# A change to a kernel

A Trainium2 kernel in raw Bass. Each change is traced through the code before it is run; then its result is given, and at the end why.

## The inputs

From the reference program:

~~~python
kernel_name = 'mk_prb_d2_jaxref_r8_0aa1d8'
~~~

The reference program's inputs, by name, type and shape:

~~~text
L0_attn_hidden_states: float32 [4, 1024, 256]
L0_attn_attention_mask: int32 [2, 512]
L0_attn_ln_g: float32 [256]
L0_attn_ln_b: float32 [256]
L0_attn_Wq: float32 [256, 256]
L0_attn_bq: float32 [256]
L0_attn_Wqa: float32 [256, 256]
L0_attn_bqa: float32 [256]
L0_attn_Wk: float32 [256, 256]
L0_attn_bk: float32 [256]
L0_attn_Wka: float32 [256, 256]
L0_attn_bka: float32 [256]
L0_attn_Wv: float32 [256, 256]
L0_attn_bv: float32 [256]
L0_ffn_lut: float32 [16]
L0_ffn_gate_idx: int32 [688, 256]
L0_ffn_up_idx: int32 [688, 256]
L0_ffn_down_idx: int32 [256, 688]
L1_attn_w_qkv: float32 [768, 256]
L1_attn_b_qkv: float32 [768]
L1_attn_w_o: float32 [256, 256]
L1_attn_b_o: float32 [256]
L1_ffn_gate_weight: float32 [8, 256]
L1_ffn_gate_w: float32 [8, 176, 256]
L1_ffn_up_w: float32 [8, 176, 256]
L1_ffn_down_w: float32 [8, 256, 176]
L1_ffn_sh_gate_w: float32 [352, 256]
L1_ffn_sh_up_w: float32 [352, 256]
L1_ffn_sh_down_w: float32 [256, 352]
~~~

## The kernel

This version passes the check below. Parts that the changes do not touch are left out, as marked.

~~~python
from contextlib import ExitStack
import concourse.bass as bass
from concourse import mybir
F32 = mybir.dt.float32
F32R = mybir.dt.float32r
BF16 = mybir.dt.bfloat16
I32 = mybir.dt.int32
ALU = mybir.AluOpType
ACT = mybir.ActivationFunctionType
AX = mybir.AxisListType
P = 128
B, S, D = 4, 1024, 256
# ... lines 13 to 16 left out
NT = B * S // P
# ... lines 18 to 27 left out
H, HD = 16, D // 16
# ... lines 29 to 33 left out
PART = 3
VW = 32
LANE = 32
def wait(eng, sem, value):
    if not isinstance(value, int) or value > 0:
        eng.wait_ge(sem, value)
# ... lines 40 to 65 left out
def build(nc, a, out, stop_after=None):
    with ExitStack() as whole:
        def persistent(name, shape, dt, ctx=whole):
            return ctx.enter_context(nc.sbuf_tensor(name, shape, dt))
        def sem(name):
            return whole.enter_context(nc.semaphore(name))
# ... lines 72 to 78 left out
        pair = persistent("stat_work", [P, 4, NT], F32)
# ... lines 80 to 91 left out
        if stop_after in (0, 1):
            block = whole.enter_context(nc.Block())
            @block.sync
            def _(sp):
                sp.dma_start(out.rearrange("b (n p) d -> p (b n) d", p=P), x_sb[:]).then_inc(stored, 16)
                sp.wait_ge(stored, 16)
def prepare_and_run_layer0(nc, a, scope, sem, x_sb, ident, mean, var, rstd, shift, stat_raw, eps_col, x_loaded):
    def sb(name, shape, dt, ctx=scope):
        return ctx.enter_context(nc.sbuf_tensor(name, shape, dt))
# ... lines 101 to 113 left out
    with ExitStack() as ctx:
# ... lines 115 to 140 left out
        def _(sp):
# ... lines 142 to 150 left out
        def _(act):
# ... lines 152 to 170 left out
        def _(pool):
# ... lines 172 to 177 left out
        def _(dve):
# ... lines 179 to 226 left out
        def _(pe):
            pe.wait_ge(w_loaded, 5 * 16)
            pe.wait_ge(small_loaded, 8 * 16)
            for i in (WQ, WK, WV):
                for c in range(KD):
                    for k in range(KD):
                        ins = pe.matmul(pb_bias[:, i * KD + c:i * KD + c + 1], w_raw[:, i, k, c * P:(c + 1) * P],
# ... lines 234 to 249 left out
def run_layer0(nc, scope, sem, x_sb, ident, rstd, shift, rstd_h, shift_h, ones, bias, w_hi, w_lo, f_hi, f_lo,
               gate_up, down):
    def sb(name, shape, dt=F32):
        return scope.enter_context(nc.sbuf_tensor(name, shape, dt))
# ... lines 254 to 260 left out
    ps = scope.enter_context(nc.psum_tensor("ps0", [P, 8, 512], F32))
# ... lines 262 to 280 left out
    def _(pe):
        def transposes(m, first=False):
            for t in range(2 * KD):
# ... lines 284 to 287 left out
                for j in range(TT):
                    ins = pe.transpose(ring[:, t, j * P:(j + 1) * P], tok[:, j, k * P:(k + 1) * P], ident[:])
                ins.then_inc(xt_ps, 1)
        def projection(i, first, hi, lo):
            for c in range(KD):
                for k in range(KD):
                    o = slice(c * P, (c + 1) * P)
                    ins = split3(pe, proj[:, c, :], w_hi[:, i, k, o], w_lo[:, i, k, o], hi[:, first + k, :],
                                 lo[:, first + k, :], k == 0, k == KD - 1)
                ins.then_inc(proj_ps, 1)
        def gate_and_up(n, c):
# ... lines 299 to 302 left out
            for w in range(2):
                for k in range(KD):
                    ins = split3(pe, ring[0:F0C[c], r + w, :], gate_up(f_hi, w, k, c), gate_up(f_lo, w, k, c),
                                 xt_hi[:, k, :], xt_lo[:, k, :], k == 0, k == KD - 1)
                ins.then_inc(gu_ps, 1)
        def down_chunk(n, c):
# ... lines 309 to 312 left out
            for j in range(TT):
# ... lines 314 to 319 left out
                ins = pe.matmul(acc[:, j, :], hid_hi[f, c % 2, t], down(f_lo, c), start=False, stop=False,
# ... lines 321 to 323 left out
        def body(n, u, last):
            wait(pe, xt_hi_ok, n * 4 + 4)
            wait(pe, xt_lo_ok, n * 4 + 4)
            wait(pe, attn_ok, n * KD)
            projection(WQ, KD, xt_hi, xt_lo)
            gate_and_up(n, 0)
            gate_and_up(n, 1)
            wait(pe, chi_ok, n * 2 * KD + KD)
            wait(pe, clo_ok, n * 2 * KD + KD)
            projection(WQA, 0, c_hi, c_lo)
            gate_and_up(n, 2)
            wait(pe, exp_ok, n * 2 * KD + KD)
            projection(WK, KD, xt_hi, xt_lo)
            down_chunk(n, 0)
            gate_and_up(n, 3)
            down_chunk(n, 1)
            gate_and_up(n, 4)
            down_chunk(n, 2)
            wait(pe, chi_ok, n * 2 * KD + 2 * KD)
            wait(pe, clo_ok, n * 2 * KD + 2 * KD)
            projection(WKA, 0, c_hi, c_lo)
            gate_and_up(n, 5)
            down_chunk(n, 3)
            wait(pe, exp_ok, n * 2 * KD + 2 * KD)
            projection(WV, KD, xt_hi, xt_lo)
            if not last:
                transposes(n + 1)
            down_chunk(n, 4)
            down_chunk(n, 5)
            wait(pe, attn_ok, n * KD + KD)
            for j in range(TT):
                for k in range(KD):
                    ins = pe.matmul(acc[:, j, k * P:(k + 1) * P], mixed[:, k, j * P:(j + 1) * P], ident[:],
                                    start=False, stop=(k == KD - 1 and j % 2 == 1), skip_group_check=True)
                if j % 2:
                    ins.then_inc(acc_ps, 1)
        steps(pe, body)
    @block.scalar
    def _(act):
# ... lines 363 to 368 left out
        def transposed(m):
            for t in range(2 * KD):
                wait(act, xt_ps, m * 4 + t + 1)
                act.activation(xt_hi[:, t, :], ring[:, t, :], ACT.Copy).then_inc(xt_hi_ok, 1)
# ... lines 373 to 378 left out
        def hidden_high(n, c):
# ... lines 380 to 383 left out
            act.activation(hid_hi[f, c % 2, :], hid[f, c % 2, :], ACT.Copy).then_inc(hid_hi_ok, 1)
        def exponentials(n, which, i):
            for c in range(KD):
                wait(act, proj_ps, n * 5 * KD + (3 * KD if which else KD) + c + 1)
                act.activation(e_sb[:, c, :], proj[:, c, :], ACT.Exp, scale=SCALE0,
                               bias=bias[:, i, c:c + 1]).then_inc(exp_ok, 1)
        twice_normalised(0)
        transposed(0)
        def body(n, u, last):
            for c in range(KD):
                wait(act, proj_ps, n * 5 * KD + c + 1)
                act.activation(q_sb[:, c, :], proj[:, c, :], ACT.Identity, bias=bias[:, WQ, c:c + 1]).then_inc(q_ok, 1)
            if not last:
                twice_normalised(n + 1)
            silu_of(n, 0)
            silu_of(n, 1)
            hidden_high(n, 0)
            hidden_high(n, 1)
            exponentials(n, 0, WQA)
            silu_of(n, 2)
            hidden_high(n, 2)
            silu_of(n, 3)
            silu_of(n, 4)
            hidden_high(n, 3)
            for c in range(KD):
                wait(act, mixed_ok, n * KD + c + 1)
                act.activation(c_hi[:, c, :], mixed[:, c, :], ACT.Copy).then_inc(chi_ok, 1)
            hidden_high(n, 4)
            exponentials(n, 1, WKA)
            silu_of(n, 5)
            hidden_high(n, 5)
            if not last:
                transposed(n + 1)
        steps(act, body)
    @block.gpsimd
    def _(pool):
        def hidden_low(n, c):
            wait(pool, hid_hi_ok, n * C0 + c + 1)
            f = slice(0, F0C[c])
            pool.tensor_tensor(hid_lo[f, c % 2, :], hid[f, c % 2, :], hid_hi[f, c % 2, :],
                               ALU.subtract).then_inc(hid_lo_ok, 1)
        def body(n, u, last):
            hidden_low(n, 0)
            hidden_low(n, 1)
            for c in range(KD):
                wait(pool, exp_ok, n * 2 * KD + c + 1)
                pool.tensor_tensor(q_sb[:, c, :], q_sb[:, c, :], e_sb[:, c, :], ALU.mult).then_inc(times_ok, 1)
            hidden_low(n, 2)
            hidden_low(n, 3)
            hidden_low(n, 4)
            for c in range(KD):
                wait(pool, exp_ok, n * 2 * KD + KD + c + 1)
                pool.tensor_tensor(q_sb[:, c, :], mixed[:, c, :], e_sb[:, c, :], ALU.mult).then_inc(times_ok, 1)
            hidden_low(n, 5)
        steps(pool, body)
    @block.vector
    def _(dve):
# ... lines 441 to 446 left out
        def transposed_low(m):
            for t in range(2 * KD):
                wait(dve, xt_hi_ok, m * 4 + t + 1)
                dve.tensor_tensor(xt_lo[:, t, :], ring[:, t, :], xt_hi[:, t, :], ALU.subtract).then_inc(xt_lo_ok, 1)
# ... lines 451 to 477 left out
        def body(n, u, last):
# ... lines 479 to 481 left out
            for c in range(KD):
                wait(dve, chi_ok, n * 2 * KD + c + 1)
                dve.tensor_tensor(c_lo[:, c, :], q_sb[:, c, :], c_hi[:, c, :], ALU.subtract).then_inc(clo_ok, 1)
# ... lines 485 to 500 left out
            for c in range(KD):
                wait(dve, chi_ok, n * 2 * KD + KD + c + 1)
                dve.tensor_tensor(c_lo[:, c, :], mixed[:, c, :], c_hi[:, c, :], ALU.subtract).then_inc(clo_ok, 1)
# ... lines 504 to 541 left out
def load_layer1(nc, a, ctx, sem, x_sb, mean, var, rstd, shift, stat_raw, eps_col, gu_hi, gu_lo, dn_hi, dn_lo, qkv_hi,
# ... lines 543 to 550 left out
        sem(n) for n in names.split())
# ... lines 552 to 557 left out
    def _(sp):
        sp.dma_start(qkv[:], a["w_qkv"].rearrange("(k p) o -> p k o", p=P)).then_inc(qkv_loaded, 16)
        sp.dma_start(rt[:], a["router"].rearrange("(k p) o -> p k o", p=P)).then_inc(qkv_loaded, 16)
        for w, (routed_w, shared_w) in enumerate((("gate_w", "sh_gate"), ("up_w", "sh_up"))):
            for k in range(KD):
# ... lines 563 to 565 left out
                sp.dma_start(gu[:, w, k, shared], a[shared_w][rows, :]).then_inc(gu_loaded, 16)
    @block.scalar
    def _(act):
# ... lines 569 to 579 left out
        act.activation(qkv_hi[:], qkv[:], ACT.Copy).then_inc(hi_ok, 1)
        act.activation(rt_hi[:], rt[:], ACT.Copy).then_inc(hi_ok, 1)
        wait(act, gu_loaded, 8 * 16)
        for w in range(2):
            for k in range(KD):
                act.activation(gu_hi[:, w, k, :], gu[:, w, k, :], ACT.Copy).then_inc(hi_ok, 1)
        wait(act, dn_loaded, (1 + C1 - CX) * 16)
        for h in range(2):
            c = slice(h * C1 // 2, (h + 1) * C1 // 2)
            act.activation(dn_hi[:, c, :], dn[:, c, :], ACT.Copy).then_inc(hi_ok, 1)
# ... lines 590 to 593 left out
    def _(pool):
# ... lines 595 to 612 left out
        pool.tensor_tensor(gu_lo[:, 1, 1, :], gu[:, 1, 1, :], gu_hi[:, 1, 1, :], ALU.subtract).then_inc(lo_pool, 1)
        wait(pool, hi_ok, 8)
        c = slice(C1 // 2, C1)
        pool.tensor_tensor(dn_lo[:, c, :], dn[:, c, :], dn_hi[:, c, :], ALU.subtract).then_inc(lo_pool, 1)
        wait(pool, lo_pool, 2)
    @block.vector
    def _(dve):
        stats_of(dve)
        wait(dve, hi_ok, 1)
        dve.tensor_tensor(qkv_lo[:], qkv[:], qkv_hi[:], ALU.subtract).then_inc(lo_dve, 1)
        wait(dve, hi_ok, 2)
        dve.tensor_tensor(rt_lo[:], rt[:], rt_hi[:], ALU.subtract).then_inc(lo_dve, 1)
        for i, (w, k) in enumerate(((0, 0), (0, 1), (1, 0))):
            wait(dve, hi_ok, 3 + i)
            dve.tensor_tensor(gu_lo[:, w, k, :], gu[:, w, k, :], gu_hi[:, w, k, :], ALU.subtract).then_inc(lo_dve, 1)
        wait(dve, hi_ok, 7)
        c = slice(0, C1 // 2)
        dve.tensor_tensor(dn_lo[:, c, :], dn[:, c, :], dn_hi[:, c, :], ALU.subtract).then_inc(lo_dve, 1)
# ... lines 631 to 637 left out
def layer1_steps(nc, scope, sem, x_sb, ident, rstd, shift, scratch, gu_hi, gu_lo, dn_hi, dn_lo, qkv_hi, qkv_lo,
                 rt_hi, rt_lo, expert_of, before8, before4, w_parts, bv_row, bo_row, qk_bias):
    def sb(name, shape, dt=F32):
        return scope.enter_context(nc.sbuf_tensor(name, shape, dt, side="right"))
# ... lines 642 to 655 left out
    ps = scope.enter_context(nc.psum_tensor("ps1", [P, 8, 512], F32))
# ... lines 657 to 663 left out
    (xtok, xt_ps, xt_hi_ok, xt_lo_ok, logits_ok, route, exp_ok, w_ready, turned_ps, w_turned_ok, qk_ps, part1, rest_ok, part2,
     part3, v_ps, v_ok, gu_ps, silu_ok, prod_ok, spread_ps, weighted_ok, hid_hi_ok, hid_lo_ok, down_ok,
     x2_ok, out_ok, ones_ok, ident_bf_ok) = (sem(n) for n in names)
# ... lines 667 to 671 left out
    def steps(eng, body):
# ... lines 673 to 676 left out
        body(NB - 1, (NB - 1) % 2, True)
# ... lines 678 to 684 left out
    def _(pe):
        def transposes(m, k):
# ... lines 687 to 692 left out
            for j in range(TT):
                ins = pe.transpose(misc[:, j * P:(j + 1) * P], x_tok[:, j, k * P:(k + 1) * P], ident[:])
            ins.then_inc(xt_ps, 1)
        def router(m, par):
            wait(pe, xt_hi_ok, m * KD + KD)
            wait(pe, xt_lo_ok, m * KD + KD)
            for j in range(TT):
                t = slice(j * P, (j + 1) * P)
                for k in range(KD):
# ... lines 702 to 705 left out
                    ins = pe.matmul(logits[:, j, :], xt_hi[:, par, k, t], rt_lo[:, k, :], start=False,
                                    stop=(k == KD - 1), skip_group_check=True)
            ins.then_inc(logits_ok, 1)
        def gate_and_up(n, par, i):
# ... lines 710 to 713 left out
            elif i == 1:
# ... lines 715 to 718 left out
            for w in range(2):
                for k in range(KD):
                    ins = split3(pe, ring[0:F1C[c], r + w, :], gu_hi[:, w, k, f], gu_lo[:, w, k, f],
                                 xt_hi[:, par, k, :], xt_lo[:, par, k, :], k == 0, k == KD - 1)
                ins.then_inc(gu_ps, 1)
# ... lines 724 to 728 left out
        def down_chunk(n, i):
# ... lines 730 to 735 left out
            for j in range(TT):
# ... lines 737 to 741 left out
                ins = pe.matmul(acc[:, j, :], hid_hi[f, i % 2, t], dn_lo[f, c, :], start=False, stop=(i == C1 - 1),
                                skip_group_check=True)
            ins.then_inc(down_ok, 1)
# ... lines 745 to 748 left out
        def body(n, par, last):
            wait(pe, silu_ok, n * C1)
            wait(pe, prod_ok, n * C1)
            for c in range(NQK):
                o = slice(c * P, (c + 1) * P)
                for k in range(KD):
                    ins = split3(pe, ring[:, c, :], qkv_hi[:, k, o], qkv_lo[:, k, o], xt_hi[:, par, k, :],
                                 xt_lo[:, par, k, :], k == 0, k == KD - 1)
                ins.then_inc(qk_ps, 1)
            for h in range(2):
                wait(pe, rest_ok, n * NQK + h + 1)
                o = slice(2 * D, 3 * D)
                for jj in range(2):
                    j = 2 * h + jj
                    t, dst = slice(j * P, (j + 1) * P), ring[:, h, jj * D:(jj + 1) * D]
                    for k in range(KD):
                        pe.matmul(dst, xt_hi[:, par, k, t], qkv_hi[:, k, o], start=(jj == 0 and k == 0), stop=False,
                                  skip_group_check=True)
                        pe.matmul(dst, xt_lo[:, par, k, t], qkv_hi[:, k, o], start=False, stop=False,
                                  skip_group_check=True)
                        ins = pe.matmul(dst, xt_hi[:, par, k, t], qkv_lo[:, k, o], start=False, stop=(k == KD - 1),
                                        skip_group_check=True)
                ins.then_inc(v_ps, 1)
            for i in range(C1):
                gate_and_up(n, par, i)
                if i == C1 - CX:
                    wait(pe, w_ready, n + 1)
                    for j in range(TT):
                        ins = pe.transpose(turned[:, j * P:(j + 1) * P], w_parts[:, j, :], ident_bf[:])
                    ins.then_inc(turned_ps, 1)
                if i >= 2:
                    down_chunk(n, i - 2)
                if ORDER1[i] < CX:
                    spread_weights(n, ORDER1[i])
                if i in TURN_AT and not last:
                    transposes(n + 1, TURN_AT.index(i))
            down_chunk(n, C1 - 2)
            if not last:
                router(n + 1, 1 - par)
            down_chunk(n, C1 - 1)
        steps(pe, body)
    @block.scalar
    def _(act):
        def transposed(m, par, k):
            wait(act, xt_ps, m * KD + k + 1)
            act.activation(xt_hi[:, par, k, :], misc, ACT.Copy).then_inc(xt_hi_ok, 1)
# ... lines 795 to 798 left out
        def second_part(n, c):
            wait(act, rest_ok, n * NQK + c + 1)
            act.activation(parts[:, c, 1, :], rest[:, c, :], ACT.Copy).then_inc(part2, 1)
# ... lines 802 to 811 left out
        def hidden_high(n, i):
# ... lines 813 to 818 left out
            act.activation(hid_hi[f, i % 2, :], hid[f, i % 2, :], ACT.Copy).then_inc(hid_hi_ok, 1)
        for k in range(KD):
            transposed(0, 0, k)
        def body(n, par, last):
            first_part(n, 0)
            first_part(n, 1)
            for c in range(2, NQK):
                second_part(n, c - 2)
                first_part(n, c)
            second_part(n, NQK - 2)
            second_part(n, NQK - 1)
            wait(act, route, n + 1)
            act.activation(score[:], logit[:], ACT.Exp).then_inc(exp_ok, 1)
            silu_of(n, 0)
            for i in range(1, C1):
                silu_of(n, i)
                hidden_high(n, i - 1)
                if i - 1 in TURN_AT and not last:
                    transposed(n + 1, 1 - par, TURN_AT.index(i - 1))
            hidden_high(n, C1 - 1)
        steps(act, body)
    @block.gpsimd
    def _(pool):
        pool.memset(v_sb[:], 0.0).then_inc(ones_ok, 1)
        wait(pool, ones_ok, 1)
        pool.memset(v_sb[:, :, :, HD:HD + 1], 1.0).then_inc(ones_ok, 1)
        wait(pool, ones_ok, 2)
        def hidden_low(n, i):
            wait(pool, hid_hi_ok, n * C1 + i + 1)
            f = slice(0, F1C[ORDER1[i]])
            pool.tensor_tensor(hid_lo[f, i % 2, :], hid[f, i % 2, :], hid_hi[f, i % 2, :],
                               ALU.subtract).then_inc(hid_lo_ok, 1)
        def body(n, par, last):
            for c in range(NQK):
                wait(pool, part2, n * NQK + c + 1)
                pool.tensor_tensor(parts[:, c, 2, :], rest[:, c, :], parts[:, c, 1, :],
                                   ALU.subtract).then_inc(part3, 1)
            for i in range(C1):
                hidden_low(n, i)
            for h in range(TT // 2):
                wait(pool, x2_ok, n * 2 + h + 1)
                t = bass.ds(n * TT + 2 * h, 2)
                pool.tensor_tensor(x_sb[:, t, :], x_sb[:, t, :],
                                   bo_row[:].rearrange("p (o d) -> p o d", o=1).broadcast_to([P, 2, D]),
                                   ALU.add).then_inc(out_ok, 1)
        steps(pool, body)
        wait(pool, out_ok, 2 * NB)
    @block.sync
    def _(sp):
        def store(b, u, base):
            for c in range(NQK):
                wait(sp, part3, base * NQK + c + 1)
# ... lines 871 to 873 left out
                sp.dma_start(dst.rearrange("b r p t -> p (b r) t"), parts[:, c, :, :]).then_inc(parts_out[c], 16)
            wait(sp, v_ok, base * 2 + 2)
            sp.dma_start(scratch["v"][bass.ds(base * TT, TT), :, :].rearrange("n p f -> p n f"),
                         v_sb[:].rearrange("p n h w -> p n (h w)")).then_inc(v_out, 16)
        with sp.Fori(0, B) as b:
            for u in range(S // BLK):
                store(b, u, b * (S // BLK) + u)
        wait(sp, v_out, NB * 16)
        for p in parts_out:
            wait(sp, p, NB * 16)
    @block.vector
    def _(dve):
        wait(dve, ones_ok, 2)
# ... lines 887 to 893 left out
        def transposed_low(m, par, k):
            wait(dve, xt_hi_ok, m * KD + k + 1)
            dve.tensor_tensor(xt_lo[:, par, k, :], misc, xt_hi[:, par, k, :], ALU.subtract).then_inc(xt_lo_ok, 1)
# ... lines 897 to 906 left out
        def ranks(chain, out_rank, values, before, n, g):
# ... lines 908 to 915 left out
            chain(dve.tensor_reduce(out_rank[:], ab, AX.X, ALU.add))
# ... lines 917 to 919 left out
        def chain_of(n):
            def chain(ins, needed=True):
                ins.then_inc(chained, 1)
# ... lines 923 to 928 left out
        def route_groups(n):
            chain = chain_of(n)
            wait(dve, exp_ok, n + 1)
            chain(dve.tensor_reduce(total[:], score[:], AX.X, ALU.add))
# ... lines 933 to 945 left out
        def route_weights(n):
# ... lines 947 to 949 left out
            for r in range(PART):
                part = w_parts[:, :, r * LANE:r * LANE + NX]
                if r < PART - 1:
                    chain(dve.tensor_copy(part, w_rest[:]))
                    chain(dve.tensor_tensor(w_rest[:], w_rest[:], part, ALU.subtract))
# ... lines 955 to 960 left out
        def body(n, par, last):
            done[0] = 1
            wait(dve, logits_ok, n + 1)
            dve.tensor_reduce(top[:], logits, AX.X, ALU.max).then_inc(chained, 1)
            wait(dve, chained, n * ROUTE_STEPS + 1)
            dve.tensor_tensor(logit[:], logits, top[:].rearrange("p (t a) -> p t a", a=1).broadcast_to([P, TT, NX]),
                              ALU.subtract).then_inc(route, 1)
            for c in range(NQK):
                wait(dve, part1, n * NQK + c + 1)
                wait(dve, part3, (n - 1) * NQK + c + 1)
                dve.scalar_tensor_tensor(rest[:, c, :], ring[:, c, :], qk_bias[:, c:c + 1], parts[:, c, 0, :],
                                         ALU.add, ALU.subtract).then_inc(rest_ok, 1)
            for h in range(2):
# ... lines 974 to 977 left out
                dve.tensor_tensor(v_sb[:, 2 * h:2 * h + 2, :, 0:HD], src,
                                  bv_row[:].rearrange("p (o h d) -> p o h d", o=1, h=H).broadcast_to([P, 2, H, HD]),
                                  ALU.add).then_inc(v_ok, 1)
            route_groups(n)
            for i in range(C1):
# ... lines 983 to 993 left out
                if i == TURN_AT[0] - 2 and not last:
                    normalised(n + 1)
                if i in TURN_AT and not last:
                    transposed_low(n + 1, 1 - par, TURN_AT.index(i))
            for h in range(TT // 2):
                wait(dve, down_ok, n * C1 + C1)
                t = bass.ds(n * TT + 2 * h, 2)
                dve.tensor_tensor(x_sb[:, t, :], x_sb[:, t, :], acc[:, 2 * h:2 * h + 2, :], ALU.add).then_inc(x2_ok, 1)
        steps(dve, body)
        wait(dve, x2_ok, 2 * NB)
HG = 4
NHG = H // HG
# ... lines 1006 to 1019 stand in the diff
PER_BATCH = sum(len(t) for t in TASKS.values())
def task_number(b, hg, task, arg):
    before = sum(len(TASKS[g]) for g in range(hg)) + [t[1:] for t in TASKS[hg]].index((task, arg))
    return b * PER_BATCH + before + 1 - CARRIED - (1 if isinstance(b, int) and b == B else 0)
def run_layer1_attention(nc, a, scope, sem, x_sb, ident, scratch, out):
    def sb(name, shape, dt=F32):
# ... lines 1026 to 1038 stand in the diff
    ps = scope.enter_context(nc.psum_tensor("ps2", [P, 8, 512], F32))
    scores = ps[:, 0:4, :].rearrange("p (u j) n -> p u j n", u=2)
# ... lines 1041 to 1049 stand in the diff
    def batches(eng, body):
        body(0, False)
        with eng.Fori(1, B - 1) as b:
            body(b, False)
        body(B - 1, True)
    def tasks_at(b, hg, s):
        for i, (at, task, arg) in enumerate(TASKS[hg]):
            carried = isinstance(b, int) and b == 0 and hg == 0 and i < CARRIED
            ended = isinstance(b, int) and b == B - 1 and hg == NHG - 1 and task == "maxima"
# ... lines 1059 to 1068 stand in the diff
    def _(sp):
        sp.dma_start(wo[:], a["w_o"].rearrange("(k p) o -> p k o", p=P)).then_inc(wo_in, 16)
        def load_qk(b, hg):
            for i, parts in enumerate(SLOTS):
                for name, stack, part in zip(("q_parts", "k_parts"), (q_stack, k_stack), parts):
                    src = scratch[name][bass.ds(b, 1), part, hg * HG * HD:(hg + 1) * HG * HD, :]
                    sp.dma_start(stack[i * HD:(i + 1) * HD, hg, :, :],
                                 src.rearrange("b (h d) t -> d (b h) t", h=HG)).then_inc(qk_in[hg], 16)
        def load_v(b, hg):
            src = scratch["v"][bass.ds(b * KT, KT), :, hg * HG * VW:(hg + 1) * HG * VW]
            sp.dma_start(v_cur[:, hg, :, :], src.rearrange("n p f -> p n f")).then_inc(v_in[hg], 16)
        def turn_maxima(number, hg):
            sp.wait_ge(spare_done, number + 1)
            for r in range(PART):
                n = UNITS // 2
                sp.dma_start(q_stack[ROWS + r:ROWS + r + 1, hg, :, :].rearrange("o j (q t) -> o (j q) t", t=P),
                             m_rows[r * n:(r + 1) * n, :]).then_inc(m_in, 16)
        load_qk(0, 0)
        load_v(0, 0)
        load_qk(0, 1)
        turn_maxima(0, 0)
        def store(b, hg, half, o):
            sp.wait_ge(spare_done, task_number(b, hg, "project", (half, o)) + 1)
            t = bass.ds(b * KT + (2 * o if half == 0 else 2 * o - 4), 2)
            sp.dma_start(out.rearrange("b (n p) d -> p (b n) d", p=P)[:, t, :], x_sb[:, t, :]).then_inc(out_done, 16)
        def body(b, last):
# ... lines 1095 to 1101 stand in the diff
                    load_v(b + (hg + 1) // NHG, (hg + 1) % NHG)
                for s in range(STEPS):
                    for task, arg in tasks_at(b, hg, s):
                        if task == "project":
                            store(b, hg, *arg)
                        if task == "maxima":
                            turn_maxima(task_number(b, hg, task, arg), (hg + 1) % NHG)
        batches(sp, body)
        for o in range(2):
            store(B, 0, 1, o)
        sp.wait_ge(out_done, 4 * B * 16)
    @block.gpsimd
# ... lines 1114 to 1130 stand in the diff
            j, qt, kh = unit(u)
            wait(pe, reduced, g * UNITS + u - 1)
# ... lines 1133 to 1148 stand in the diff
            if task == "turn":
                done = (b * NHG + hg) * 2 + (1 if arg == 0 else 0)
                pe.wait_ge(o_out, done)
                for t in range(4):
                    ins = pe.transpose(spare[:, t * P:(t + 1) * P], o_sb[:, t * P:(t + 1) * P], ident[:])
            elif task == "maxima":
                pe.wait_ge(split_ok, b * NHG + hg + 2)
                ins = pe.transpose(spare[0:PART * UNITS // 2, 0:P // 2].bitcast(BF16),
                                   m_parts[:].rearrange("p r n -> p (r n)"), ident_b[:])
            elif task == "features":
                half, k = arg
                for t in range(4):
                    ins = pe.transpose(spare[:, t * P:(t + 1) * P], att[:, 4 * half + t, k * P:(k + 1) * P], ident[:])
            else:
                half, o = arg
                for tt in range(2):
                    t, dst = slice((2 * o + tt) * P, (2 * o + tt + 1) * P), spare[:, tt * D:(tt + 1) * D]
                    for k in range(KD):
                        pe.matmul(dst, at_hi[:, k, t], wo_hi[:, k, :], start=(tt == 0 and k == 0), stop=False,
                                  skip_group_check=True)
                        pe.matmul(dst, at_lo[:, k, t], wo_hi[:, k, :], start=False, stop=False, skip_group_check=True)
                        ins = pe.matmul(dst, at_hi[:, k, t], wo_lo[:, k, :], start=False, stop=(k == KD - 1),
                                        skip_group_check=True)
            ins.then_inc(spare_ps, 1)
        pe.wait_ge(ones_ok, 1)
        pe.wait_ge(ident_ok, 1)
        pe.wait_ge(wo_lo_ok, 1)
        pe.wait_ge(qk_in[0], 2 * len(SLOTS) * 16)
        for u in range(UNITS):
            max_block(0, 0, u)
        pe.wait_ge(split_ok, 1)
# ... lines 1180 to 1202 stand in the diff
        for task, arg in TAIL:
            spare_task(task_number(B, 0, task, arg), B, 0, task, arg)
    @block.scalar
    def _(act):
# ... lines 1207 to 1219 stand in the diff
            else:
                before = (b, hg - 1) if hg else (b - 1, NHG - 1)
                act.wait_ge(spare_ps, task_number(*before, "turn", 0) + 1)
            act.activation(o_sb[:], o_ps[:], ACT.Copy).then_inc(o_out, 1)
# ... lines 1224 to 1241 stand in the diff
            if task == "features":
                high(task_number(B, 0, task, arg), arg)
    @block.vector
    def _(dve):
# ... lines 1246 to 1269 stand in the diff
                h = (b * NHG + hg) * 2 + (0 if arg == 0 else -1)
                src = spare[:, :].rearrange("p (t j w) -> p t j w", t=4, j=HG)
                dve.reciprocal(inv[:], src[:, :, :, HD]).then_inc(inv_ok, 1)
                dve.wait_ge(inv_ok, h + 1)
                g = hg if arg == 0 else (hg - 1) % NHG
                half = arg
                dst = att[:, 4 * half:4 * half + 4, g * HG * HD:(g + 1) * HG * HD]
# ... lines 1277 to 1285 stand in the diff
                dve.tensor_tensor(at_lo[:, k, :], spare[:, :], at_hi[:, k, :], ALU.subtract).then_inc(spare_done, 1)
            else:
                half, o = arg
# ... lines 1289 to 1310 stand in the diff
_T = {"L0_attn_Wq": "Wq", "L0_attn_Wk": "Wk", "L0_attn_Wv": "Wv", "L0_attn_Wqa": "Wqa", "L0_attn_Wka": "Wka",
      "L0_ffn_gate_idx": "gate_idx", "L0_ffn_up_idx": "up_idx", "L0_ffn_down_idx": "down_idx",
      "L1_attn_w_qkv": "w_qkv", "L1_attn_w_o": "w_o", "L1_ffn_gate_weight": "router", "L1_ffn_gate_w": "gate_w",
      "L1_ffn_up_w": "up_w", "L1_ffn_down_w": "down_w", "L1_ffn_sh_gate_w": "sh_gate", "L1_ffn_sh_up_w": "sh_up",
      "L1_ffn_sh_down_w": "sh_down"}
_COLUMNS = {"L0_attn_bq": "bq", "L0_attn_bk": "bk", "L0_attn_bv": "bv", "L0_attn_bqa": "bqa", "L0_attn_bka": "bka",
            "L0_attn_ln_g": "ln_g", "L0_attn_ln_b": "ln_b", "L1_attn_b_qkv": "b_qkv"}
_ROWS = {"L0_ffn_lut": "lut", "L1_attn_b_qkv": "b_qkv_row", "L1_attn_b_o": "b_o"}
def lay_out(inputs):
    import numpy as _np
    laid = {"x": _np.ascontiguousarray(inputs["L0_attn_hidden_states"]).reshape(B * S, D)}
    for name, short in _T.items():
        laid[short] = _np.ascontiguousarray(_np.swapaxes(_np.asarray(inputs[name]), -1, -2))
# ... lines 1324 to 1339 left out
~~~

## The check

Each version is built for the chip and then run in the instruction-level simulator with its race detector on. The run must end, and the outputs must be finite and agree with the reference within bounds. A version can fail by a data race, a semaphore race, a deadlock, NaN or inf, wrong values, a read of memory that it has not written, or a refusal by the build. The simulator fills memory that was never written with NaN and refuses most reads of bytes that still belong to an earlier tile.

## Change 1, to the kernel above

~~~diff
--- before.py
+++ after.py
@@ -1006,14 +1006,15 @@
 NG = B * NHG
 KT = S // P
 HALF = S // 2
-STEPS = 2 * KT * 2
+STEPS = 2 * KT
 UNITS = HG * KT * 2
-LEAD = 8
+PER_STEP = UNITS // STEPS
+LEAD = 3
 ROWS = 6 * HD
 SLOTS = ((0, 0), (1, 0), (2, 0), (0, 1), (1, 1), (0, 2))
-TASKS = {hg: [(2, "turn", 1), (18, "turn", 0), (26, "maxima", 0)] for hg in range(NHG)}
-TASKS[0] += [(5, "features", (1, 0)), (7, "features", (1, 1)), (10, "project", (1, 0)), (12, "project", (1, 1))]
-TASKS[NHG - 1] += [(20, "features", (0, 0)), (21, "features", (0, 1)), (22, "project", (0, 0)), (24, "project", (0, 1))]
+TASKS = {hg: [(1, "turn", 1), (8, "turn", 0), (13, "maxima", 0)] for hg in range(NHG)}
+TASKS[0] += [(2, "features", (1, 0)), (3, "features", (1, 1)), (5, "project", (1, 0)), (6, "project", (1, 1))]
+TASKS[NHG - 1] += [(9, "features", (0, 0)), (10, "features", (0, 1)), (11, "project", (0, 0)), (12, "project", (0, 1))]
 for tasks in TASKS.values():
     tasks.sort()
 CARRIED = 5
@@ -1026,13 +1027,13 @@
         return scope.enter_context(nc.sbuf_tensor(name, shape, dt))
     q_stack, k_stack = (sb(n, [P, NHG, HG, S], BF16) for n in ("q_stack", "k_stack"))
     v_cur = sb("v_cur", [P, NHG, KT, HG * VW])
-    probs = sb("probs", [P, 2, 2, HALF])
+    probs = sb("probs", [P, 2, HG, HALF])
     o_sb = sb("o_sb", [P, HALF])
     att = sb("att", [P, KT, D])
     at_hi, at_lo = sb("at_hi", [P, KD, HALF], F32R), sb("at_lo", [P, KD, HALF], F32R)
     wo, wo_hi, wo_lo = sb("wo", [P, KD, D]), sb("wo_hi", [P, KD, D], F32R), sb("wo_lo", [P, KD, D], F32R)
     inv = sb("inv", [P, 4, HG])
-    half_max, neg_max, m_rest = sb("half_max", [P, UNITS]), sb("neg_max", [P, UNITS // 2]), sb("m_rest", [P, UNITS // 2])
+    half_max, neg_max, m_rest = sb("half_max", [P, 2, UNITS]), sb("neg_max", [P, UNITS // 2]), sb("m_rest", [P, 2, UNITS // 2])
     m_parts = sb("m_parts", [P, PART, UNITS // 2], BF16)
     m_rows = sb("m_rows", [PART * UNITS // 2, P], BF16)
     ident_b = sb("ident_b", [P, P], BF16)
@@ -1041,9 +1042,9 @@
     maxima, o_ps, spare = ps[:, 4:6, :], ps[:, 6, :], ps[:, 7, :]
     qk_in = [sem(f"at_qk_in{i}") for i in range(NHG)]
     v_in = [sem(f"at_v_in{i}") for i in range(NHG)]
-    names = ("at_wo_in at_wo_hi at_wo_lo at_ones at_ident at_scores_ps at_exp at_pv at_max_ps at_reduced at_o_out "
+    names = ("at_wo_in at_wo_hi at_wo_lo at_ones at_ident at_scores_ps at_exp at_pv at_max_ps at_reduced at_min at_o_out "
              "at_spare_ps at_spare_done at_split at_m_in at_inv at_high at_out").split()
-    (wo_in, wo_hi_ok, wo_lo_ok, ones_ok, ident_ok, scores_ps, exp_ok, pv_ok, max_ps, reduced, o_out, spare_ps,
+    (wo_in, wo_hi_ok, wo_lo_ok, ones_ok, ident_ok, scores_ps, exp_ok, pv_ok, max_ps, reduced, min_ok, o_out, spare_ps,
      spare_done, split_ok, m_in, inv_ok, high_ok, out_done) = (sem(n) for n in names)
     TAIL = [(task, arg) for _, task, arg in TASKS[0][:CARRIED]]
     block = scope.enter_context(nc.Block())
@@ -1059,10 +1060,10 @@
             if at == s and not carried and not ended:
                 yield task, arg
     def max_units(b, hg, s, last):
-        ahead, u = (1, s + LEAD) if s < STEPS - LEAD else (2, s + LEAD - STEPS)
+        ahead, at = (1, s + LEAD) if s < STEPS - LEAD else (2, s + LEAD - STEPS)
         if last and hg + ahead >= NHG:
             return []
-        return [(b * NHG + hg + ahead, (hg + ahead) % NHG, 2 * u + i) for i in range(2)]
+        return [(b * NHG + hg + ahead, (hg + ahead) % NHG, PER_STEP * at + i) for i in range(PER_STEP)]
     def unit(u):
         return u // (2 * KT), u // 2 % KT, u % 2
     @block.sync
@@ -1095,7 +1096,7 @@
             for hg in range(NHG):
                 g = b * NHG + hg
                 if not (last and hg >= NHG - 2):
-                    wait(sp, scores_ps, (g - 1) * STEPS)
+                    wait(sp, scores_ps, (g - 1) * STEPS * 2)
                     load_qk(b + (hg + 2) // NHG, (hg + 2) % NHG)
                 if not (last and hg == NHG - 1):
                     wait(sp, pv_ok, (g - 2) * STEPS)
@@ -1114,17 +1115,36 @@
     def _(pool):
         pool.memset(k_stack[ROWS:P, :, :, :], 1.0).then_inc(ones_ok, 1)
         pool.wait_ge(ones_ok, 1)
+        in_split = sem("at_in_split")
+        def split_maxima(g):
+            pool.wait_ge(min_ok, g + 1)
+            pool.tensor_copy(m_parts[:, 0, :], neg_max[:]).then_inc(in_split, 1)
+            pool.wait_ge(in_split, g * 4 + 1)
+            pool.tensor_tensor(m_rest[:, 0, :], neg_max[:], m_parts[:, 0, :], ALU.subtract).then_inc(in_split, 1)
+            pool.wait_ge(in_split, g * 4 + 2)
+            pool.tensor_copy(m_parts[:, 1, :], m_rest[:, 0, :]).then_inc(in_split, 1)
+            pool.wait_ge(in_split, g * 4 + 3)
+            pool.tensor_tensor(m_rest[:, 1, :], m_rest[:, 0, :], m_parts[:, 1, :], ALU.subtract).then_inc(in_split, 1)
+            pool.wait_ge(in_split, g * 4 + 4)
+            pool.tensor_copy(m_parts[:, 2, :], m_rest[:, 1, :]).then_inc(split_ok, 1)
+        def body(b, last):
+            for hg in range(NHG):
+                if not (last and hg == NHG - 1):
+                    pool.wait_ge(scores_ps, (b * NHG + hg) * STEPS * 2 + 1)
+                    split_maxima(b * NHG + hg + 1)
+        split_maxima(0)
+        batches(pool, body)
     @block.tensor
     def _(pe):
-        def score_block(b, hg, t, s):
-            if s == 0:
+        def score_block(b, hg, t, s, pair):
+            if s == 0 and pair == 0:
                 pe.wait_ge(qk_in[hg], (b + 1) * 2 * len(SLOTS) * 16)
                 pe.wait_ge(m_in, (b * NHG + hg + 1) * PART * 16)
-            wait(pe, exp_ok, t - 1)
-            half, kt, pair = s // (2 * KT), s // 2 % KT, s % 2
+            wait(pe, exp_ok, 2 * t + pair - 1)
+            half, kt = s // KT, s % KT
             for jj in range(2):
                 j = 2 * pair + jj
-                ins = pe.matmul(scores[:, s % 2, jj, :], k_stack[0:ROWS + PART, hg, j, kt * P:(kt + 1) * P],
+                ins = pe.matmul(scores[:, pair, jj, :], k_stack[0:ROWS + PART, hg, j, kt * P:(kt + 1) * P],
                                 q_stack[0:ROWS + PART, hg, j, half * HALF:(half + 1) * HALF], start=True, stop=True)
             ins.then_inc(scores_ps, 1)
         def max_block(g, hg, u):
@@ -1133,16 +1153,15 @@
             pe.matmul(maxima[:, u % 2, :], q_stack[0:ROWS, hg, j, qt * P:(qt + 1) * P],
                       k_stack[0:ROWS, hg, j, kh * HALF:(kh + 1) * HALF], start=True, stop=True).then_inc(max_ps, 1)
         def weighted_values(b, hg, t, s):
-            half, kt, pair = s // (2 * KT), s // 2 % KT, s % 2
+            half, kt = s // KT, s % KT
             if s == 0:
                 pe.wait_ge(v_in[hg], (b + 1) * 16)
-            if kt == 0 and pair == 0:
+            if kt == 0:
                 wait(pe, o_out, (b * NHG + hg) * 2 + half)
-            pe.wait_ge(exp_ok, t + 1)
-            for jj in range(2):
-                j = 2 * pair + jj
+            pe.wait_ge(exp_ok, 2 * t + 2)
+            for j in range(HG):
                 ins = pe.matmul(o_ps[32 * j:32 * j + VW, :], v_cur[:, hg, kt, j * VW:(j + 1) * VW],
-                                probs[:, s % 2, jj, :], start=(kt == 0), stop=(kt == KT - 1))
+                                probs[:, s % 2, j, :], start=(kt == 0), stop=(kt == KT - 1))
             ins.then_inc(pv_ok, 1)
         def spare_task(n, b, hg, task, arg):
             wait(pe, spare_done, n)
@@ -1180,23 +1199,33 @@
         pe.transpose(spare[0:PART * UNITS // 2, 0:P // 2].bitcast(BF16), m_parts[:].rearrange("p r n -> p (r n)"),
                      ident_b[:]).then_inc(spare_ps, 1)
         pe.wait_ge(qk_in[1], 2 * len(SLOTS) * 16)
-        for u in range(2 * LEAD):
+        for u in range(PER_STEP * LEAD):
             max_block(1, 1, u)
-        score_block(0, 0, 0, 0)
+        for pair in range(2):
+            score_block(0, 0, 0, 0, pair)
         def body(b, last):
             for hg in range(NHG):
                 g = b * NHG + hg
                 for s in range(STEPS):
                     t = g * STEPS + s
-                    if s < STEPS - 1:
-                        score_block(b, hg, t + 1, s + 1)
-                    elif not (last and hg == NHG - 1):
-                        score_block(b + (hg + 1) // NHG, (hg + 1) % NHG, t + 1, 0)
-                    for mg, mh, u in max_units(b, hg, s, last):
-                        if u == 0:
-                            pe.wait_ge(qk_in[mh], (b + (hg + 2) // NHG + 1) * 2 * len(SLOTS) * 16)
-                        max_block(mg, mh, u)
+                    units = max_units(b, hg, s, last)
+                    def next_scores(pair):
+                        if s < STEPS - 1:
+                            score_block(b, hg, t + 1, s + 1, pair)
+                        elif not (last and hg == NHG - 1):
+                            score_block(b + (hg + 1) // NHG, (hg + 1) % NHG, t + 1, 0, pair)
+                    def next_maxima(i):
+                        if units:
+                            max_block(*units[i])
+                    if units and units[0][2] == 0:
+                        pe.wait_ge(qk_in[units[0][1]], (b + (hg + 2) // NHG + 1) * 2 * len(SLOTS) * 16)
+                    next_scores(0)
+                    next_maxima(0)
+                    next_scores(1)
+                    next_maxima(1)
+                    next_maxima(2)
                     weighted_values(b, hg, t, s)
+                    next_maxima(3)
                     for task, arg in tasks_at(b, hg, s):
                         spare_task(task_number(b, hg, task, arg), b, hg, task, arg)
         batches(pe, body)
@@ -1207,13 +1236,14 @@
         act.wait_ge(wo_in, 16)
         act.activation(wo_hi[:], wo[:], ACT.Copy).then_inc(wo_hi_ok, 1)
         def exponentials(t, s):
-            act.wait_ge(scores_ps, t + 1)
-            wait(act, pv_ok, t - 1)
-            act.activation(probs[:, s % 2, :, :], scores[:, s % 2, :, :], ACT.Exp,
-                           scale=1.0 / HD ** 0.5).then_inc(exp_ok, 1)
+            for pair in range(2):
+                act.wait_ge(scores_ps, 2 * t + pair + 1)
+                wait(act, pv_ok, t - 1)
+                act.activation(probs[:, s % 2, 2 * pair:2 * pair + 2, :], scores[:, pair, :, :], ACT.Exp,
+                               scale=1.0 / HD ** 0.5).then_inc(exp_ok, 1)
         def take_out(b, hg, half):
             h = (b * NHG + hg) * 2 + (0 if half == 0 else -1)
-            act.wait_ge(pv_ok, (h + 1) * (STEPS // 2))
+            act.wait_ge(pv_ok, (h + 1) * KT)
             if half == 0:
                 if not (isinstance(b, int) and b == 0 and hg == 0):
                     act.wait_ge(spare_ps, task_number(b, hg, "turn", 1) + 1)
@@ -1224,18 +1254,25 @@
         def high(n, arg):
             act.wait_ge(spare_ps, n + 1)
             act.activation(at_hi[:, arg[1], :], spare[:, :], ACT.Copy).then_inc(high_ok, 1)
+        def maxima_out(g, n):
+            act.wait_ge(spare_ps, n + 1)
+            wait(act, m_in, g * PART * 16)
+            act.activation(m_rows[:], spare[0:PART * UNITS // 2, 0:P // 2].bitcast(BF16), ACT.Copy).then_inc(spare_done, 1)
+        maxima_out(0, 0)
         def body(b, last):
             for hg in range(NHG):
                 g = b * NHG + hg
                 for s in range(STEPS):
                     exponentials(g * STEPS + s, s)
-                    if s == STEPS // 2:
+                    if s == KT:
                         take_out(b, hg, 0)
                     if s == 0 and not (isinstance(b, int) and b == 0 and hg == 0):
                         take_out(b, hg, 1)
-                    for task, arg in tasks_at(b, hg, s):
+                    for task, arg in tasks_at(b, hg, s - 1):
                         if task == "features":
                             high(task_number(b, hg, task, arg), arg)
+                        if task == "maxima":
+                            maxima_out(g + 1, task_number(b, hg, task, arg))
         batches(act, body)
         take_out(B, 0, 1)
         for task, arg in TAIL:
@@ -1246,24 +1283,9 @@
         dve.tensor_copy(ident_b[:], ident[:]).then_inc(ident_ok, 1)
         dve.wait_ge(wo_hi_ok, 1)
         dve.tensor_tensor(wo_lo[:], wo[:], wo_hi[:], ALU.subtract).then_inc(wo_lo_ok, 1)
-        in_split = sem("at_in_split")
-        def reduce_block(g, u):
+        def reduce_block(g, hg, u):
             dve.wait_ge(max_ps, g * UNITS + u + 1)
-            dve.tensor_reduce(half_max[:, u:u + 1], maxima[:, u % 2, :], AX.X, ALU.max, negate=True).then_inc(reduced, 1)
-        def split_maxima(g):
-            halves = half_max[:].rearrange("p (n k) -> p n k", k=2)
-            dve.wait_ge(reduced, g * UNITS + UNITS)
-            dve.tensor_tensor(neg_max[:], halves[:, :, 0], halves[:, :, 1], ALU.min).then_inc(in_split, 1)
-            dve.wait_ge(in_split, g * 5 + 1)
-            dve.tensor_copy(m_parts[:, 0, :], neg_max[:]).then_inc(in_split, 1)
-            dve.wait_ge(in_split, g * 5 + 2)
-            dve.tensor_tensor(m_rest[:], neg_max[:], m_parts[:, 0, :], ALU.subtract).then_inc(in_split, 1)
-            dve.wait_ge(in_split, g * 5 + 3)
-            dve.tensor_copy(m_parts[:, 1, :], m_rest[:]).then_inc(in_split, 1)
-            dve.wait_ge(in_split, g * 5 + 4)
-            dve.tensor_tensor(neg_max[:], m_rest[:], m_parts[:, 1, :], ALU.subtract).then_inc(in_split, 1)
-            dve.wait_ge(in_split, g * 5 + 5)
-            dve.tensor_copy(m_parts[:, 2, :], neg_max[:]).then_inc(split_ok, 1)
+            dve.tensor_reduce(half_max[:, hg % 2, u:u + 1], maxima[:, u % 2, :], AX.X, ALU.max, negate=True).then_inc(reduced, 1)
         def spare_task(n, b, hg, task, arg):
             dve.wait_ge(spare_ps, n + 1)
             if task == "turn":
@@ -1277,9 +1299,6 @@
                 dve.tensor_tensor(dst.rearrange("p t (j d) -> p t j d", j=HG), src[:, :, :, 0:HD],
                                   inv[:].rearrange("p t (j o) -> p t j o", o=1).broadcast_to([P, 4, HG, HD]),
                                   ALU.mult).then_inc(spare_done, 1)
-            elif task == "maxima":
-                dve.wait_ge(m_in, (b * NHG + hg + 1) * PART * 16)
-                dve.tensor_copy(m_rows[:], spare[0:PART * UNITS // 2, 0:P // 2].bitcast(BF16)).then_inc(spare_done, 1)
             elif task == "features":
                 half, k = arg
                 dve.wait_ge(high_ok, 4 * b + 2 * half + k + 1 - (4 if half else 0))
@@ -1289,22 +1308,26 @@
                 tile = bass.ds(b * KT + 4 * half - (KT if half else 0) + 2 * o, 2)
                 dve.tensor_tensor(x_sb[:, tile, :], x_sb[:, tile, :],
                                   spare[:, :].rearrange("p (t d) -> p t d", t=2), ALU.add).then_inc(spare_done, 1)
+        def whole_maxima(g, hg):
+            halves = half_max[:, hg % 2, :].rearrange("p (n k) -> p n k", k=2)
+            wait(dve, split_ok, g)
+            dve.wait_ge(reduced, g * UNITS + UNITS)
+            dve.tensor_tensor(neg_max[:], halves[:, :, 0], halves[:, :, 1], ALU.min).then_inc(min_ok, 1)
         for u in range(UNITS):
-            reduce_block(0, u)
-        split_maxima(0)
-        dve.wait_ge(spare_ps, 1)
-        dve.tensor_copy(m_rows[:], spare[0:PART * UNITS // 2, 0:P // 2].bitcast(BF16)).then_inc(spare_done, 1)
-        for u in range(2 * LEAD):
-            reduce_block(1, u)
+            reduce_block(0, 0, u)
+        whole_maxima(0, 0)
+        for u in range(PER_STEP * LEAD):
+            reduce_block(1, 1, u)
         def body(b, last):
             for hg in range(NHG):
                 for s in range(STEPS):
                     if s == STEPS - LEAD and not (last and hg == NHG - 1):
-                        split_maxima(b * NHG + hg + 1)
-                    for g, _, u in max_units(b, hg, s, last):
-                        reduce_block(g, u)
+                        whole_maxima(b * NHG + hg + 1, (hg + 1) % NHG)
+                    for unit_of in max_units(b, hg, s, last):
+                        reduce_block(*unit_of)
                     for task, arg in tasks_at(b, hg, s):
-                        spare_task(task_number(b, hg, task, arg), b, hg, task, arg)
+                        if task != "maxima":
+                            spare_task(task_number(b, hg, task, arg), b, hg, task, arg)
         batches(dve, body)
         for task, arg in TAIL:
             spare_task(task_number(B, 0, task, arg), B, 0, task, arg)
~~~

### Trace

1. The diff in order.
- Constants: `STEPS` 32 to 16, `PER_STEP` = 64 // 16 = 4, `LEAD` 3, new `TASKS` steps.
- Buffers: `probs` holds four heads per slot; `half_max` and `m_rest` gain two slots.
- Semaphores: `min_ok` is added to names and tuple.
- `max_units` yields four units per step.
- SP: the `scores_ps` wait gains a factor of 2 as `STEPS` is halved.
- Pool: receives `split_maxima`, with `in_split` at four counts per group.
- PE: `score_block` takes `pair`; `weighted_values` covers four heads; maxima are interleaved.
- ACT: two exponentials per step, `maxima_out`, feature tasks one step later.
- DVE: loses the split and the `m_rows` copy, gains `whole_maxima`.

2. Names and space. The name string and the tuple both hold 19 entries, with `at_min` and `min_ok` each after reduced. `probs` grows from 8 to 16 KiB. The visible large tensors are stacks 64, v 16, probs 16, o_sb 2, att 8, at 8, wo 6 and x_sb 32 KiB, about 152 KiB against roughly 208 usable, so nothing here is near the limit.

3. Are the units complete and in order? The preamble does group 1 units 0..11. Step 0 gives `at` = 3, units 12..15; step 12 gives `at` = 15, units 60..63; step 13 gives the group after next, units 0..3; step 15 ends at 11. The next group resumes at 12. The tuples `(g, hg, u)` match both `max_block` and `reduce_block`. Before unit u, `wait(pe, reduced, g * UNITS + u - 1)` means unit u-2 was reduced, so banks 4 and 5 alternate safely.

4. Are the score banks protected? Pair 0 uses banks 0 and 1, pair 1 banks 2 and 3. For step t+1, pair 0 waits `exp_ok` >= 2t+1, the increment of exponential (t, 0); pair 1 waits 2t+2. At t=0 the values are -1 and 0 and are skipped. ACT reads pair `p` after `scores_ps` >= 2t+p+1. Closed.

5. Are `probs` and `o_ps` protected? ACT waits `pv_ok` >= t-1, so step t-2, the same slot, is finished. PE waits `exp_ok` >= 2t+2 before reading all four heads. `take_out` half 0 of group g waits (2g+1)*8, steps 0..7, and PE at step 8 waits `o_out` >= 2g+1. At step 0, half 1 of the old group waits 16g. Head j lies in `probs` slot 2*pair+jj and goes to quadrant j, each with its own `start`. Per the Trainium skill's PSUM page, a start clears only the quadrants written, so heads in one bank do not disturb each other.

6. Can the split on Pool meet stale or overwritten data? `min_ok` >= g+1 orders the first read of `neg_max`. Inside, waits 4g+1 to 4g+4 follow each producer, and the last copy raises `split_ok`. This matters because the GPSIMD page gives no completion order between Pool instructions without a semaphore; each dependent pair has one here. DVE rewrites `neg_max` for g after `wait(dve, split_ok, g)`, meaning split g-1 ended. That also frees `m_rest` through `min_ok`.

7. Is `m_parts` overwritten before its transpose? Split g+1 waits `scores_ps` >= 32g+1. That score block waited `m_in` >= 48(g+1), which follows the three DMAs, which follow `spare_done` from ACT, which follows the transpose of group g. Split 0 has no earlier reader. The order holds.

8. Is `half_max` safe? Group 0 fills slot 0, group 1 slot 1. Group 2 begins slot 0 at step 13 of group 0, after `whole_maxima(1, 1)`, whose wait `split_ok` >= 1 implies the group 0 read completed through `min_ok`. The reading instruction itself waits `reduced` >= 64g+64, covering the newest reductions. A middle g repeats this with parity swapped.

9. `spare_done` now has two incrementing engines. Could a wait be met by the wrong one? PE waits `spare_done` >= n before task n, and each consumer waits `spare_ps` >= n+1. Only one task is open, so the increments form a chain. DVE skips maxima by `if task != "maxima"`, and ACT raises exactly one for it. Step 13 maxima is taken by ACT at step 14 through `s - 1`; no task sits on step 15, so none is dropped. Numbering: `task_number(0, 0, "turn", 0)` = 0+5+1-5 = 1, following preamble task 0.

10. `m_rows`: ACT waits `m_in` >= 48(g+1) before writing for group g+1, so the previous DMAs have finished. The DMA page requires the full count, and all three earlier DMAs are inside it. The bf16 PSUM read is legal for ScalarE by the PSUM page.

11. Deadlock around step 13. PE maxima task waits `split_ok` >= g+2. Pool needs `min_ok` >= g+2 from DVE at its step 13, which needs reductions through step 12 and `split_ok` >= g+1, already met. PE's unit 2 at step 13 waits on a reduction placed after `whole_maxima`, which needs nothing from PE step 13. ACT reaches `maxima_out` after exponentials 14, whose scores came from PE step 13. SP then sends rows, and PE at step 15 finds `m_in` complete. No cycle.

12. Deadlock around features. DVE at step 2 waits `high_ok`, which ACT gives at step 3 after exponentials 3. Those scores were issued in PE step 2, and `pv_ok` needs only step 1. PE may stall at unit 2 of step 3 on DVE, but ACT is not waiting for that. The same pattern holds at 9 and 10.

13. Loads. `load_qk` for g+2 replaces the slot of g-2, whose last block is count 32(g-1), exactly the new wait; the max blocks of g-2 precede it on PE. The v wait (g-2)*16 covers group g-3. PE waits the right `qk_in` at unit 0. In the last batch no Pool split, DVE maximum or PE task runs for group 16, so counts end equal. Preamble: DVE reduces 64, forms the minimum, Pool splits, PE transposes, ACT copies, SP sends; no step needs a later one.

14. The riskiest new access is Pool's rewrite of `m_parts` while PE may still transpose the old one; `pool.wait_ge(scores_ps, (b * NHG + hg) * STEPS * 2 + 1)` closes it. Next is the shared `spare_done`, closed by `wait(pe, spare_done, n)`. No fault was found in the printed lines, so the forecast is a pass.

Verdict before the run: it passes the check (chance of passing: 90 in 100).

### Result

The version passed the check.

## Why change 1 passed

A near version deadlocked:

~~~text
DeadlockException: Deadlock detected!
simulate(): machine quiescent with 43 timeline(s) still parked — deadlock:
  core 0 I-14223: parked on SemWait { wait: SyncWait { sync_type: semaphore, id: 217, ant_name: Some("at_spare_done"), wait_mode: sem_ge_imm, wait_value: Some(75), wait_reg: None }, receive_overhead_ns: 29 }
  core 0 I-16181: parked on SemWait { wait: SyncWait { sync_type: semaphore, id: 211, ant_name: Some("at_pv"), wait_mode: sem_ge_imm, wait_value: Some(256), wait_reg:
~~~

From that version to this one:

~~~diff
--- before.py
+++ after.py
@@ -1013,7 +1013,7 @@
 ROWS = 6 * HD
 SLOTS = ((0, 0), (1, 0), (2, 0), (0, 1), (1, 1), (0, 2))
-TASKS = {hg: [(1, "turn", 1), (9, "turn", 0), (13, "maxima", 0)] for hg in range(NHG)}
+TASKS = {hg: [(1, "turn", 1), (8, "turn", 0), (13, "maxima", 0)] for hg in range(NHG)}
 TASKS[0] += [(2, "features", (1, 0)), (3, "features", (1, 1)), (5, "project", (1, 0)), (6, "project", (1, 1))]
-TASKS[NHG - 1] += [(10, "features", (0, 0)), (11, "features", (0, 1)), (12, "project", (0, 0)), (14, "project", (0, 1))]
+TASKS[NHG - 1] += [(9, "features", (0, 0)), (10, "features", (0, 1)), (11, "project", (0, 0)), (12, "project", (0, 1))]
 for tasks in TASKS.values():
     tasks.sort()
~~~

The easiest place to break was the task count at the end. `task_number` takes a task's index in the sorted list, while `tasks_at` skips "maxima" when b == B - 1 and hg == NHG - 1. A skipped task leaves a gap in the numbers that `wait(pe, spare_done, n)` expects for each later task whose number `task_number` does not correct. This rule comes from the code.

In this version `(12, "project", (0, 1))` sorts before `(13, "maxima", 0)`. With 20 tasks per batch and 13 before the last group, that project gets 60 + 13 + 5 + 1 - 5 = 74. Tasks 0 to 73 give exactly 74 increments. The skipped maxima comes last, and `task_number` subtracts 1 for b == B, so the first TAIL task gets 80 + 0 + 1 - 5 - 1 = 75, which is met.

The near version placed project (0, 1) at step 14, after maxima. Its index becomes 6 and its number 75, while only 74 increments exist. The message shows that wait: `at_spare_done` with value 75. PE stops in step 14, so the last weighted values never run, and `take_out(B, 0, 1)` waits for 32 * 8 = 256 on `at_pv`, the second parked wait. The step numbers of the half-0 turn, the half-0 features and project (0, 0) also differ there, but 75 follows from the sort order alone.

On a chip. No chip run of this version is shown, and a pass in the simulator leaves that open.

The trace in hindsight. The forecast was right. Step 9 came nearest: it showed the single chain through `spare_done` and checked one number, 1 for the first half-0 turn. Step 13 noted that in the last batch no task runs for group 16, which is the skipped maxima task of the last group, and ended with "so counts end equal", without computing 74 for the last project or 75 for the first TAIL task. That conclusion is true, but the place of maxima in the sorted list, which decides it, was not examined. The result settles in the simulator the doubts of steps 6 to 8 on the Pool split and of steps 11 and 12 on waiting cycles.

To carry over. When a static task table is re-timed and one entry is skipped in the last trip, recompute the semaphore number of each task sorted after that entry, and of the tail, against the increments really made.
